# A change to a kernel

A Trainium2 kernel in raw Bass. Each change is traced through the code before it is run; then its result is given, and at the end why.

## The inputs

From the reference program:

~~~python
kernel_name = 'mk_flamingo_gated_d2_seqx_r8_421dc9'
~~~

The reference program's inputs, by name, type and shape:

~~~text
x: float32 [4, 256, 256]
ctx_1024: float32 [4, 256, 128]
mask_BxS2_bf1: bool [4, 256]
g_xattn: float32 [2]
g_ffn: float32 [2]
L0_xattn_in_proj_w: float32 [256, 128]
L0_xattn_conv_w: float32 [256, 1, 4]
L0_xattn_conv_b: float32 [256]
L0_xattn_x_proj_w: float32 [40, 256]
L0_xattn_dt_proj_w: float32 [256, 8]
L0_xattn_dt_proj_b: float32 [256]
L0_xattn_A_log: float32 [256, 16]
L0_xattn_D: float32 [256]
L0_ffn_gate_w: float32 [64, 256]
L0_ffn_wg: float32 [64, 256, 96]
L0_ffn_wu: float32 [64, 256, 96]
L0_ffn_wd: float32 [64, 96, 256]
L1_xattn_Wq: float32 [256, 2048]
L1_xattn_Wk: float32 [128, 1024]
L1_xattn_Wv: float32 [128, 1024]
L1_xattn_Wo: float32 [2048, 256]
L1_ffn_w1: float32 [1024, 256]
L1_ffn_b1: float32 [1024]
L1_ffn_ln_g: float32 [1024]
L1_ffn_ln_b: float32 [1024]
L1_ffn_w2: float32 [256, 1024]
L1_ffn_b2: float32 [256]
~~~

## The kernel

This version passes the check below. Parts that the changes do not touch are left out, as marked.

~~~python
from contextlib import ExitStack
import concourse.bass as bass
from concourse import mybir
ALU = mybir.AluOpType
ACT = mybir.ActivationFunctionType
AX = mybir.AxisListType
F32 = mybir.dt.float32
F32R = mybir.dt.float32r
BF16 = mybir.dt.bfloat16
I32 = mybir.dt.int32
U32 = mybir.dt.uint32
U8 = mybir.dt.uint8
P = 128
class Chain:
    def __init__(self, engine, sem):
        self.engine, self.sem, self.base, self.n = engine, sem, 0, 0
# ... lines 17 to 24 left out
B, L, H, DM = 4, 256, 256, 128
NT = B * L // P
NS, NCONV, DTR = 16, 4, 8
DT = H // P
E, K, CAP, I = 64, 8, 64, 96
SLOTS = E * CAP
NH, NKV, DH = 16, 8, 128
FI = 1024
# ... lines 33 to 46 left out
def build_program(nc, t, out):
    with ExitStack() as ctx:
# ... lines 49 to 51 left out
        def sem(name):
            return ctx.enter_context(nc.semaphore(name))
        ps = ctx.enter_context(nc.psum_tensor("ps", [P, 8, 512], F32))
        xrows = nc.dram_tensor("token_rows", (B * L + 1, ROW), F32, kind="Internal").ap()
        bc_rows = nc.dram_tensor("state_rows", (2 * NS, B * L), F32, kind="Internal").ap()
        eout = nc.dram_tensor("expert_out", (SLOTS + 1, H), F32, kind="Internal").ap()
        ident = sb("ident", [P, P])
        identb = sb("identb", [P, P], BF16)
        ones = sb("ones", [P, P])
        onesb = sb("onesb", [P, P], BF16)
        through = sb("through", [P, P], BF16)
        mhalf = sb("mhalf", [P, 8])
        spare_table = sb("spare_table", [P, 2])
        x = sb("x", [P, NT, H])
# ... lines 66 to 71 stand in the diff
        wtop = sb("wtop", [P, 4])
        tg = sb("tg", [P, 4])
        stats = sb("stats", [P, NT, 6])
        mv = sb("mv", [P, NT, 2])
        ve = sb("ve", [P, NT])
        rstd = sb("rstd", [P, NT])
        idx_x = sb("idx_x", [P, NG * 2], I32)
        idx_g = sb("idx_g", [P, NT * K], I32)
        mbias = sb("mbias", [P, B, L], BF16)
        alive = sb("alive", [P, B])
        wgu = sb("wgu", [P, RING, 2, GROUP, 2 * I])
        wdn = sb("wdn", [P, RING, GROUP, H])
        gwT = sb("gwT", [P, 2, E])
        pexp = sb("pexp", [P, NT, E])
        top8 = sb("top8", [P, NT, K])
        ebuf = sb("ebuf", [P, 8 * H])
        with ExitStack() as turned_scope:
            z_first = sb("z_first", [P, 2, DT * P], F32, turned_scope)
# ... lines 90 to 92 left out
        below = ebuf[:, 0:H].bitcast(BF16).rearrange("p (c e) -> p c e", c=NT)
# ... lines 94 to 97 left out
        share = ebuf[:, 6 * H:8 * H].rearrange("p (c e) -> p c e", c=NT)
        chosen = ebuf[:, 4 * H:5 * H].bitcast(BF16).rearrange("p (c e) -> p c e", c=NT)
        counts = ebuf[:, 5 * H:6 * H].bitcast(BF16).rearrange("p (c e) -> p c e", c=NT)
        def msb(name, shape, dt=F32):
            return sb(name, shape, dt, mamba_scope)
        nmax = msb("nmax", [P, 4])
        lsub = msb("lsub", [P, 4, E])
        left = msb("left", [P, 4, E])
        convw = msb("convw", [P, DT, NCONV])
        convb = msb("convb", [P, DT])
        dtw = msb("dtw", [P, DT, DTR])
        dtb = msb("dtb", [P, DT])
        alog = msb("alog", [P, DT, NS])
        amat = msb("amat", [P, DT, NS])
        dskip = msb("dskip", [P, DT])
        u = msb("u", [P, DT, B * L])
        dtv = msb("dtv", [P, DT, B * L])
        du = msb("du", [P, DT, B * L])
        sz = msb("sz", [P, NT, L])
        nmr = msb("nmr", [P, NT])
        dbu = msb("dbu", [P, 4, 512])
        brow = msb("brow", [P, BRING, 2, 512])
        hc = msb("hc", [P, 2, 512])
        low_steps, high_steps = (v[:].rearrange("p d n -> p (d n)").bitcast(BF16) for v in (u, du))
        low_steps = low_steps.rearrange("p (c q k e) -> p c q k e", c=NT, q=4, k=8)
        high_steps = high_steps.rearrange("p (k c e) -> p k c e", k=8, c=NT)
        laid = [dtv[:].rearrange("p d n -> p (d n)")[:, 392 + 512 * k:904 + 512 * k] for k in range(2)]
        hst = msb("hst", [P, 4, 512])
        xrow = hst[0:2 * NS].rearrange("p j n -> p (j n)")[:, 0:B * L]
        with ExitStack() as turned_scope:
            z_second = sb("z_second", [P, 2, DT * P], F32, turned_scope)
            c_rows = sb("c_rows", [P, NT, NS], F32, turned_scope)
        mk8 = msb("mk8", [P, B, L], U8)
        gw_nat = msb("gw_nat", [E, H])
        win = msb("win", [P, DT, DM])
        xpw = msb("xpw", [DTR + 2 * NS, H])
        xpT = msb("xpT", [P, DT, P])
        dtwT = msb("dtwT", [P, H])
# ... lines 136 to 142 stand in the diff
        def folded_pair(name):
            with ExitStack() as raw_scope:
                full = sb(f"{name}_full", [P, NH, H], F32, raw_scope)
            return full, sb(f"{name}1", [P, NH, H], F32R)
        mqk_full, mqk_low = folded_pair("mqk")
        with ExitStack() as early_scope:
            early_gate_up, early_down = [], []
            for g in range(EARLY):
                early_gate_up.append(sb(f"wgu_early{g}", [P, 2, GROUP, 2 * I], F32, early_scope))
                early_down.append(sb(f"wdn_early{g}", [P, GROUP, H], F32, early_scope))
                if g == 0:
                    sb("early_pad", [P, 120], F32, early_scope)
        mqk = [sb("mqk0", [P, NH, H], F32R), mqk_low]
        nvo = [sb("nvo0", [P, NH, H], F32R)]
# ... lines 157 to 171 left out
        results = [xn[:, 4:6, :], xn[:, 6:8, :], pexp[:].rearrange("p (q n) e -> p q (n e)", q=2)]
# ... lines 173 to 175 left out
        wq = psb("wq", [P, NKV, 2, L])
# ... lines 177 to 185 left out
        pos = spent[:, 0:NT * E].rearrange("p (c e) -> p c e", c=NT)
        iota_e, iota_slot = spent[:, 512:512 + E], spent[:, 576:576 + E]
        eid = spent[:, 640:704].bitcast(U32).rearrange("p (c k) -> p c k", c=NT)
        eidf = spent[:, 704:768].rearrange("p (c k) -> p c k", c=NT)
        over = spent[:, 768:1280].rearrange("p (c e) -> p c e", c=NT)
        hot = spent[:, 768:768 + K * E].rearrange("p (k e) -> p k e", k=K)
        slotk = spent[:, 1792:1856].rearrange("p (c k) -> p c k", c=NT)
        slotg = spent[:, 1920:1984].rearrange("p (c k) -> p c k", c=NT)
# ... lines 194 to 253 left out
        xf = xn[:, 4:6, :]
# ... lines 255 to 267 left out
        d_zero, d_kv, d_qo, d_ffn = sem("d_zero"), sem("d_kv"), sem("d_qo"), sem("d_ffn")
# ... lines 269 to 298 left out
        sp_relu, du_ready = sem("sp_relu"), sem("du_ready")
        dtraw_done, sp_exp, sp_u, sp_ln, dt_ready = (sem("dtraw_done"), sem("sp_exp"), sem("sp_u"), sem("sp_ln"),
                                                     sem("dt_ready"))
        a_ready = sem("a_ready")
        d_b = [sem(f"d_b{k}") for k in range(BRING)]
        d_c = sem("d_c")
        ve_ready, rstd_ready = sem("ve_ready"), sem("rstd_ready")
        nmr_ready, small_ready = sem("nmr_ready"), sem("small_ready")
        da_ready, pool_dbu = sem("da_ready"), sem("pool_dbu")
        scanned, hc_ready, y_added, y_read = sem("scanned"), sem("hc_ready"), sem("y_added"), sem("y_read")
        yz_ready, yT_ready, x1_ready = sem("yz_ready"), sem("yT_ready"), sem("x1_ready")
# ... lines 310 to 356 left out
        def bank(k):
            return ps[:, k, :]
# ... lines 359 to 365 left out
        def _(sp_):
            dma = sp_.dma_start
            dma(ctx_tm[:], t["ctx_1024"].rearrange("b (c p) d -> p (b c) d", p=P)).then_inc(d_ctx, 16)
            with nc.allow_non_contiguous_dma(reason="a few hundred values"):
# ... lines 370 to 376 left out
                dma(dtb[:], t["L0_xattn_dt_proj_b"].rearrange("(t p) -> p t", p=P)).then_inc(d_small, 16)
                dma(dskip[:], t["L0_xattn_D"].rearrange("(t p) -> p t", p=P)).then_inc(d_small, 16)
# ... lines 379 to 420 left out
            sp_.wait_ge(dt_ready, 2)
# ... lines 422 to 447 left out
            for hb in range(2):
                sp_.wait_ge(xn_ready, 4 * hb + 4)
                dma(xrows[512 * hb:512 * hb + 512, 0:H].rearrange("(c p) h -> p c h", p=P),
                    xn[:, 4 * hb:4 * hb + 4, :]).then_inc(d_rows, 16)
                if hb == 0:
                    sp_.wait_ge(yz_ready, 3)
# ... lines 454 to 505 left out
        def _(pool):
            chain = Chain(pool, pool_steps)
            nc.gpsimd.memset(ident[:], 0.0).then_inc(pool_steps, 1)
# ... lines 509 to 512 left out
            chain.link(nc.gpsimd.affine_select(out=ident[:], in_=ident[:], compare_op=ALU.not_equal, fill=1.0, base=0,
                                               pattern=[[-1, P]], channel_multiplier=1))
            nc.gpsimd.tensor_copy(identb[:], ident[:]).then_inc(consts_ready, 1)
# ... lines 516 to 520 left out
            nc.gpsimd.tensor_tensor(rstd[:], ve[:], mhalf[:], ALU.pow).then_inc(rstd_ready, 1)
# ... lines 522 to 529 left out
                nc.gpsimd.tensor_tensor(dbu[:, j, :], du[:, j % 2, at:at + 512], brow[:, pair % BRING, j // 2, :],
                                        ALU.mult).then_inc(pool_dbu, 1)
            def later_inputs(d):
                pool.wait_ge(dt_ready, d + 1)
                pool.wait_ge(u_ready, 4)
                nc.gpsimd.tensor_tensor(du[:, d, 512:1024], dtv[:, d, 512:1024], u[:, d, 512:1024], ALU.mult)\
                    .then_inc(du_ready, 1)
            def root(hb):
                pool.wait_ge(ve_ready, 2 + hb)
                nc.gpsimd.tensor_tensor(rstd[:, 4 * hb:4 * hb + 4], ve[:, 4 * hb:4 * hb + 4], mhalf[:, 0:4],
                                        ALU.pow).then_inc(rstd_ready, 1)
            def scale_out():
                pool.wait_ge(y_read, 1)
                for d in range(DT):
# ... lines 544 to 553 stand in the diff
                if pair in (4, 6):
                    later_inputs((pair - 4) // 2)
                if pair == NS // 2 + 1:
# ... lines 557 to 563 stand in the diff
                .then_inc(consts_ready, 1)
            nc.gpsimd.iota(iota_slot, [[CAP, E]], base=-1, channel_multiplier=0, allow_small_or_imprecise_dtypes=True)\
                .then_inc(consts_ready, 1)
            nc.gpsimd.iota(iota_tok, [[1, L]], base=0, channel_multiplier=0, allow_small_or_imprecise_dtypes=True)\
                .then_inc(consts_ready, 1)
            def take_rows(g):
                if g >= RING:
                    pool.wait_ge(hg_ready, g - RING + 1)
                for q in range(2):
                    nc.gpsimd.indirect_dma_start(
                        xe[:, g % RING, q, :], None, xrows,
                        bass.IndirectOffsetOnAxis(ap=idx_x[:, 2 * g + q:2 * g + q + 1], axis=0),
                        bounds_check=B * L, oob_is_err=False).then_inc(d_xe[g % RING], 16)
            pool.wait_ge(d_zero, 48)
# ... lines 578 to 675 left out
            tail_root(1, 1, 1)
        @block.scalar
        def _(act):
            chain = Chain(act, act_steps)
            A = nc.scalar.activation
            act.wait_ge(pool_steps, 2)
            A(spare_table[:, 0:1], ones[:, 0:1], ACT.Silu)
            act.wait_ge(zeros_ready, 2)
            for k in range(2):
                act.wait_ge(ctxT_in_psum, k + 1)
                A(ctxT[:, 2 * k:2 * k + 2, PAD:], bank(k).rearrange("p (b l) -> p b l", b=2), ACT.Copy)\
                    .then_inc(ctxT_ready, 1)
            act.wait_ge(winT_in_psum, 1)
            A(winT[:, 1, 0, :], bank(4)[:, 0:P], ACT.Copy).then_inc(winT_ready, 1)
# ... lines 690 to 707 stand in the diff
                act.wait_ge(dtraw_done, 3 + d)
                chain.link(A(sp[2 * d][:], ps[:, 2 * d:2 * d + 2, :].rearrange("p a b -> p (a b)"), ACT.Abs,
                             bias=dtb[:, d:d + 1]))
                A(sp[2 * d + 1][:], sp[2 * d][:], ACT.Exp, scale=-1.0).then_inc(sp_exp, 1)
# ... lines 712 to 720 stand in the diff
                    act.wait_ge(scanned, i - 1)
                else:
                    act.wait_ge(dt_ready, i + 1)
                A(bank(d).rearrange("p (b l) -> p b l", b=2)[:, :, 1:],
                  dtv[:, d, at:at + 512].rearrange("p (b l) -> p b l", b=2)[:, :, 1:],
                  ACT.Exp, scale=amat[:, d, n:n + 1]).then_inc(da_ready, 1)
            def take_c_rows():
                act.wait_ge(winT_in_psum, 4)
                A(c_rows[:].rearrange("p c n -> p (c n)"), bank(7)[:, 0:NT * NS], ACT.Copy).then_inc(z_copied, 1)
            def scale_turned(pair, half):
                hb, m = divmod(pair, NS // 2)
                act.wait_ge(z_in_psum, 2 * pair + half + 1)
                if half == 0:
                    wait_count(act, y_added, 4 * pair)
                    act.wait_ge(z_copied, 1)
                for q in range(2):
# ... lines 737 to 742 stand in the diff
                    .then_inc(xn_ready, 1)
            def rows_turned(hb, k):
                act.wait_ge(xnT_in_psum, 2 * hb + k + 1)
                A(dtv[:, k, 512 * hb:512 * hb + 512], bank(6 + k if hb else 5), ACT.Copy).then_inc(xnT_ready, 1)
            def exps_of(hb):
                act.wait_ge(lsub_ready, hb + 1)
                A(pexp[:, 4 * hb:4 * hb + 4, :], lsub[:], ACT.Exp).then_inc(pexp_ready, 1)
            def take_folded(n):
                g, k = n % NKV, 1 - n // NKV
                act.wait_ge(mn_done, n + 1)
                A(folded[k][:, 2 * g:2 * g + 2].rearrange("p a b -> p (a b)"), bank(n % 4), ACT.Copy)\
                    .then_inc(mn_copied, 1)
            for pair in range(PAIRS):
                decay(pair, 0)
                decay(pair, 1)
                if pair == 0:
                    take_c_rows()
                else:
                    scale_turned(pair - 1, 0)
                    scale_turned(pair - 1, 1)
                decay(pair, 2)
                if pair == NS // 2 + 4:
                    normal_rows(0)
                    normal_rows(1)
                if pair == NS // 2 + 5:
                    rows_turned(0, 0)
# ... lines 769 to 774 stand in the diff
            exps_of(0)
            for n, k in enumerate((2, 3, 0, 1)):
                act.wait_ge(kvT_in_psum, n + 1)
                dst = (wkT, wvT)[k // 2]
                A(dst[:, 4 * (k % 2):4 * (k % 2) + 4, :].rearrange("p a b -> p (a b)"), bank(n), ACT.Copy)\
                    .then_inc(kvT_ready, 1)
            take_folded(0)
            rows_turned(1, 0)
            rows_turned(1, 1)
            take_folded(1)
            take_folded(2)
            exps_of(1)
            take_folded(3)
# ... lines 788 to 790 left out
            def turned_wq(g):
# ... lines 792 to 794 left out
                A(wqT[:, g % 2].rearrange("p a b -> p (a b)"), bank(6 + g % 2), ACT.Copy).then_inc(wqT_ready, 1)
            turned_wq(0)
            for g in range(NKV):
                if g + 1 < NKV:
                    turned_wq(g + 1)
                if g == 1:
                    act.wait_ge(idx_in_psum, 1)
                    act.wait_ge(cum_read, 2)
                    A(pos, counts, ACT.Copy).then_inc(pos_ready, 1)
# ... lines 804 to 806 left out
            def turn(g):
                act.wait_ge(xeT_in_psum, g + 1)
                wait_count(act, gu_done, g - 1)
                A(xeT[:, g % 2].rearrange("p q k c -> p (q k c)"), bank(g % 2), ACT.Copy).then_inc(xeT_ready, 1)
# ... lines 811 to 815 left out
            def turned_rows(g):
                act.wait_ge(turned_h, g + 1)
                wait_count(act, down_done, g - 1)
                A(hT[:, g % 2, :], ps[0:I, 6, 0:2 * P], ACT.Copy).then_inc(hT_ready, 1)
            def take_out(g):
# ... lines 821 to 824 left out
                for q in range(2):
                    last = A(results[g % 3][:, q, :], ps[:, 4 + g % 2, H * q:H * q + H], ACT.Copy,
# ... lines 827 to 830 left out
                A(eo_hi[:, g % 2], results[g % 3], ACT.Copy).then_inc(eo_hi_ready, 1)
            def take_out_last():
# ... lines 833 to 838 left out
                for q in range(2):
                    found, share = ps[:, 4 + g % 2, H * q:H * q + H], slot_share[:, g % RING, q:q + 1]
                    A(results[g % 3][:, q, :], found, ACT.Copy, scale=share).then_inc(eo_ready, 1)
                    A(eo_hi[:, g % 2, q, :], found, ACT.Copy, scale=share).then_inc(eo_hi_ready, 1)
            def folded_high(n):
# ... lines 844 to 847 left out
                A((mqk, nvo)[k][0][:, 2 * g:2 * g + 2].rearrange("p a b c -> p (a b c)" if k == 0 else "p a b -> p (a b)"),
                  folded[k][:, 2 * g:2 * g + 2].rearrange("p a b -> p (a b)"), ACT.Copy).then_inc(mn_hi, 1)
# ... lines 850 to 864 left out
            for k in (0, 2, 1, 3):
# ... lines 866 to 868 left out
                A(dst, bank((k + 1) % 4).bitcast(BF16), ACT.Copy).then_inc(wternT_ready, 1)
            def context_high(b):
                wait_count(act, s_done, NH * (b - 1))
                A(cT[0][:, b % 2], ctxT[:, b, PAD:], ACT.Copy).then_inc(c_hi, 1)
            def context_rows(b):
                wait_count(act, av_done, NH * (b - 1))
                A(cS[:, b % 2], ctx_tm[:, 2 * b:2 * b + 2, :], ACT.Copy, scale=alive[:, b:b + 1]).then_inc(rows_ready, 1)
            def norm_high(b):
                if b == 0:
                    for j in range(2):
                        act.wait_ge(xnT3_in_psum, j + 1)
                        A(xnT3[0][:, 0, j, :], norm_out(0, j), ACT.Copy).then_inc(xnT3_hi, 1)
                    return
                act.wait_ge(xnT3_in_psum, b + 2)
                A(xnT3[0][:, b % 2].rearrange("p a b -> p (a b)"), bank(2), ACT.Copy).then_inc(xnT3_hi, 1)
            def q_high(b, h):
# ... lines 885 to 887 left out
                A(qT[0][:, h % 2], query_out(i), ACT.Copy).then_inc(q_hi, 1)
            def exps(b, h):
# ... lines 890 to 892 left out
                for tt in range(2):
                    last = A(pr[:, h % 2, tt, :], sneg[:, h % 2, tt, :], ACT.Exp, scale=-1.0,
                             bias=smin[:, h % 2, tt:tt + 1], accum_out=psum_[:, h % 2, tt:tt + 1])
                last.then_inc(p_exp, 1)
            def turned_p(b, h):
# ... lines 898 to 900 left out
                A(pT[:, h % 2].rearrange("p a b -> p (a b)"), bank(4), ACT.Copy).then_inc(pT_ready, 1)
            def o_high(b, h):
# ... lines 903 to 905 left out
                A(oT[0][:, h % 2], bank(3 + 2 * (h % 2))[:, 0:L], ACT.Copy).then_inc(o_hi, 1)
            def preload(at, function):
                A(spare_act[:, at:at + 1], mhalf[:, 0:1], function)
            def turned(f):
                act.wait_ge(f_qT_in_psum, f + 1)
                A(xqT, bank(2).bitcast(BF16)[:, 0:2 * H], ACT.Copy).then_inc(f_qT, 1)
# ... lines 912 to 918 left out
            def deviations(f, k):
                act.wait_ge(f_mean, 2 * TURNED + f + 1)
                act.wait_ge(f_act, 6 * f + 2 + k)
                A(squared, hbuf[:, k, :], ACT.Square, bias=fmean[:, k:k + 1], accum_out=fdev[:, k:k + 1])\
# ... lines 923 to 927 left out
            def turned_hidden(f, k):
                act.wait_ge(f_hqT_in_psum, 2 * f + k + 1)
                A(hqT[:, FI * k:FI * k + FI], bank(7 - 5 * k).bitcast(BF16), ACT.Copy).then_inc(f_hqT, 1)
            def tail_turned(k):
                act.wait_ge(f_qT_in_psum, B + k)
                A(xqT[:, H * k:H * k + H], bank(k).bitcast(BF16)[:, 0:H], ACT.Copy).then_inc(f_qT, 1)
# ... lines 934 to 938 left out
            def tail_gelu(k, n):
                act.wait_ge(f_gated, 2 * B - 2 + 2 * k + n + 1)
                part = hbuf[:, k, 512 * n:512 * n + 512]
                A(part, part, ACT.Gelu, scale=0.5, accum_out=fhalf[:, k, n:n + 1]).then_inc(f_act, 1)
            def tail_deviation(k):
                act.wait_ge(f_mean, 2 * TURNED + B + k)
                act.wait_ge(f_act, 6 * B - 6 + 3 * k + 2)
                A(squared, hbuf[:, k, :], ACT.Square, bias=fmean[:, k:k + 1], accum_out=fdev[:, k:k + 1])\
# ... lines 947 to 951 left out
            def tail_rounded(n):
                act.wait_ge(f_scaled, 2 * B - 2 + n + 1)
                A(hq[:, 512 * n:512 * n + 512], hbuf[:, 0, 512 * n:512 * n + 512], ACT.Copy, bias=-MAGIC)\
                    .then_inc(f_hq, 1)
            def tail_turned_hidden(n):
                act.wait_ge(f_hqT_in_psum, 2 * B - 2 + n + 1)
                A(hqT[:, 512 * n:512 * n + 512], bank(5 - 3 * n).bitcast(BF16)[:, 0:512], ACT.Copy).then_inc(f_hqT, 1)
# ... lines 959 to 1040 left out
        def _(pe):
# ... lines 1042 to 1046 left out
            for k in range(2):
                for j in range(4):
                    last = pe.transpose(ps[:, k, P * j:P * j + P], ctx_tm[:, 4 * k + j, :], ident[:])
                last.then_inc(ctxT_in_psum, 1)
            pe.wait_ge(d_win, 32)
            pe.transpose(ps[:, 4, 0:P], win[:, 1, :], ident[:]).then_inc(winT_in_psum, 1)
            pe.wait_ge(zeros_ready, 3)
            for k in range(NCONV):
                last = pe.transpose(ps[:, 5, P * k:P * k + P], wink[:, 0, k, :], ident[:])
# ... lines 1056 to 1070 left out
            for d in range(DT):
                pe.transpose(ps[:, 4, n_x * d:n_x * d + n_x], xpw[:, P * d:P * d + P], ident[0:n_x, 0:n_x])
            for d in range(DT):
                pe.transpose(ps[0:DTR, 5, P * d:P * d + P], dtw[:, d, :], ident[:])
            for d in range(2):
                last = pe.transpose(ps[:, 6, E * d:E * d + E], gw_nat[:, P * d:P * d + P], ident[0:E, 0:E])
# ... lines 1077 to 1079 left out
            for hb in range(2):
                for d in range(DT):
                    pe.wait_ge(u_ready, 2 * hb + d + 1)
                    last = pe.matmul(bank(4 + hb), xpT[:, d, :], u[:, d, 512 * hb:512 * hb + 512],
                                     start=(d == 0), stop=(d == 1))
                last.then_inc(xdbl_done, 1)
            for hb in range(2):
                pe.wait_ge(dtlow_ready, hb + 1)
                for d in range(DT):
                    pe.matmul(bank(2 * d + hb), dtwT[32:32 + DTR, P * d:P * d + P],
                              dtlow[32:32 + DTR, 512 * hb:512 * hb + 512], start=True, stop=True)\
                        .then_inc(dtraw_done, 1)
            for c in range(NT):
                for d in range(DT):
# ... lines 1094 to 1104 stand in the diff
                pe.wait_ge(z_copied, 2 * pair + 1)
                for half in range(2):
                    for q in range(2):
                        for d in range(DT):
                            at = DT * P * half + P * q
                            last = pe.transpose(bank(6 + half)[:, DT * P * q + P * d:DT * P * q + P * d + P],
                                                hst[:, 2 + d, at:at + P], ident[:])
                    last.then_inc(z_in_psum, 1)
            def turn_back(pair):
                pe.wait_ge(z_copied, 2 * pair + 3)
                for d in range(DT):
                    for c in range(4):
                        done = pe.matmul(bank(2 + d)[:, P * c:P * c + P],
                                         (z_first, z_second)[c // 2][:, c % 2, P * d:P * d + P], ident[:],
                                         start=False, stop=(pair == NS // 2 - 1 and c == 3))
                    done.then_inc(y_added, 1)
            def keep_busy(k, count):
                for _ in range(count):
                    pe.transpose(ps[:, k, 0:P], ident[:], ident[:])
            def turn_out(hb, b):
                pe.wait_ge(yz_ready, 2 * hb + 1)
                if hb == 0:
                    wait_count(pe, x1_ready, b)
                for lt in range(2):
                    for d in range(DT):
                        last = pe.transpose(ps[:, 4 + b if hb else 5, H * lt + P * d:H * lt + P * d + P],
                                            u[:, d, 512 * hb + L * b + P * lt:512 * hb + L * b + P * lt + P], ident[:])
                last.then_inc(yT_ready, 1)
            def turn_normal(hb, k):
# ... lines 1134 to 1136 left out
                for c in (2 * k, 2 * k + 1):
                    pe.wait_ge(xn_ready, 4 * hb + c + 1)
                    for d in range(2):
                        last = pe.transpose(ps[:, 6 + k if hb else 5, H * (c % 2) + P * d:H * (c % 2) + P * d + P],
                                            xn[:, 4 * hb + c, P * d:P * d + P], ident[:])
                last.then_inc(xnT_in_psum, 1)
            def logits_of(hb):
                pe.wait_ge(xnT_ready, 2 * hb + 2)
                for c in range(4):
                    for d in range(2):
                        last = pe.matmul(ps[:, 4 if hb else 5, E * c:E * c + E],
                                         dtv[:, c // 2, 512 * hb + L * (c % 2) + P * d:][:, 0:P], gwT[:, d, :],
# ... lines 1149 to 1155 left out
            def cumulate(hb):
# ... lines 1157 to 1160 left out
                for c in range(4 * hb, 4 * hb + 4):
                    for e in range(4 * hb, c + 1):
                        last = pe.matmul(ps[:, 5, E * (c % 4):E * (c % 4) + E], (through if c == e else onesb)[:],
                                         chosen[:, e, :], start=(hb == 0 and e == 0),
                                         stop=(c == e and (hb == 0 or c == NT - 1)))
                last.then_inc(cum_in_psum, 1)
            def count(hb):
# ... lines 1168 to 1172 left out
                for q in range(4):
                    for c in range(4 * hb, 4 * hb + 4):
                        done = pe.matmul(ps[:, 4, P * q:P * q + P], low_steps[:, c, q].rearrange("p k e -> p (k e)"),
                                         high_steps[:, :, c, 16 * q:16 * q + 16], start=False, stop=(q == 3 and c == NT - 1))
# ... lines 1177 to 1187 left out
            def turn_kv(n):
                k = (2, 3, 0, 1)[n]
                src = (wk, wvv)[k // 2]
                for j in range(4):
                    at = P * (4 * (k % 2) + j)
                    last = pe.transpose(ps[:, n, P * j:P * j + P], src[:, at:at + P], ident[:])
# ... lines 1194 to 1198 left out
                    last = pe.matmul(ps[:, g % 4, L * hh:L * hh + L], wvT[:, g, :], wo[:, 2 * g + hh, :],
                                     start=True, stop=True)
                last.then_inc(mn_done, 1)
            for pair in range(PAIRS - 1):
                if pair == NS // 2:
                    turn_states(pair)
                add_out(pair, 0)
                if pair != NS // 2:
                    turn_states(pair)
                add_out(pair, 1)
                if pair == NS // 2 + 1:
                    turn_out(0, 0)
                if pair == NS // 2 + 4:
                    turn_normal(0, 0)
# ... lines 1213 to 1218 stand in the diff
                    turn_normal(0, 1)
            for j in range(4):
                add_out(PAIRS - 1, j)
            pe.wait_ge(d_kv, 32)
            turn_kv(0)
            turn_kv(1)
            keep_busy(4, 12)
            turn_out(1, 0)
            turn_out(1, 1)
            turn_kv(2)
            turn_kv(3)
            cumulate(0)
            pe.wait_ge(d_qo, WEIGHT_PARTS)
            fold_out(0)
# ... lines 1233 to 1247 left out
            def turn_wq(g):
                if g > 1:
                    pe.wait_ge(wqT_ready, g - 1)
                for hh in range(2):
                    for j in range(2):
                        last = pe.transpose(ps[:, 6 + g % 2, L * hh + P * j:L * hh + P * j + P],
                                            wq[:, g, j, P * hh:P * hh + P], ident[:])
# ... lines 1255 to 1270 left out
            def turn_rows(g):
                pe.wait_ge(d_xe[g % RING], 32 * (g // RING + 1))
                wait_count(pe, xeT_ready, g - 1)
                for q in range(2):
                    for k in range(2):
                        last = pe.transpose(ps[:, g % 2, 2 * P * q + P * k:2 * P * q + P * k + P],
                                            xe[:, g % RING, q, k:H:2], ident[:])
# ... lines 1278 to 1292 left out
            def turn_h(g):
                pe.wait_ge(hg_ready, g + 1)
                wait_count(pe, hT_ready, g)
                for q in range(2):
                    last = pe.transpose(ps[0:I, 6, P * q:P * q + P], hg[:, g % 2, q, :], ident[:])
# ... lines 1298 to 1321 left out
            def turn_ternary(k):
# ... lines 1323 to 1325 left out
                for j in range(8):
                    if k < 2:
                        part, at = src[:, H * j + P * k:H * j + P * k + P], P * j
                    else:
                        part = src[:, FI * (j % 2) + P * (4 * (k - 2) + j // 2):][:, 0:P]
                        at = H * (j // 2) + P * (j % 2)
                    last = pe.transpose(bank((k + 1) % 4).bitcast(BF16)[:, at:at + P], part, identb[:])
# ... lines 1333 to 1355 left out
            for k in range(24):
                pe.transpose(ps[:, 4 + k % 2, 0:P], ident[:], ident[:])
# ... lines 1358 to 1361 left out
            def turn_xn3(b):
# ... lines 1363 to 1367 left out
                for j in range(2):
                    for cc in range(2):
                        last = pe.transpose(norm_out(b, j)[:, P * cc:P * cc + P],
                                            xn[:, cc, P * j:P * j + P], ident[:])
# ... lines 1372 to 1397 left out
            def turn_p(b, h):
# ... lines 1399 to 1401 left out
                for st in range(2):
                    for tt in range(2):
                        last = pe.transpose(ps[:, 4, L * st + P * tt:L * st + P * tt + P],
                                            pn[:, h % 2, tt, P * st:P * st + P], ident[:])
# ... lines 1406 to 1489 left out
            def tail_out(k, first=0, end=FT):
                pe.wait_ge((o_ready, x3_ready)[k], (NH * B, B + 1)[k])
                for j in range(first, end):
# ... lines 1493 to 1545 left out
            tail_turn_hidden(0, 1)
            tail_out(0, 0, FT // 2)
            tail_turn_hidden(1, 0)
            tail_turn_hidden(1, 1)
            tail_out(0, FT // 2, FT)
            tail_out(1)
        @block.vector
        def _(dve):
            V = nc.vector
            chain = Chain(dve, dve_steps)
            V.memset(zeros[:], 0.0).then_inc(zeros_ready, 1)
            V.memset(ctxT[:, :, 0:PAD], 0.0).then_inc(zeros_ready, 1)
            chain.step(V.memset(xpT[:], 0.0))
            dve.wait_ge(d_win, 32)
# ... lines 1560 to 1570 stand in the diff
                                                      total[:, :, back:], ALU.mult, ALU.add))
                V.scalar_tensor_tensor(total[:, :, PAD:], found[:, :, 0:L - PAD], convw[:, 1, 0:1],
                                       total[:, :, PAD:], ALU.mult, ALU.add).then_inc(taps_done, 1)
# ... lines 1574 to 1579 stand in the diff
            chain.wait()
            for c in range(NT):
                chain.step(V.bn_aggr(mv[:, c, :], stats[:, c, :]))
# ... lines 1583 to 1590 stand in the diff
            V.tensor_copy(xpT[:, :, 0:2 * NS], small[:, :, DTR:])
# ... lines 1592 to 1598 stand in the diff
                dve.wait_ge(xdbl_done, hb + 1)
                V.tensor_copy(dtlow[32:32 + DTR, 512 * hb:512 * hb + 512], bank(4 + hb)[32:32 + DTR, :])\
                    .then_inc(dtlow_ready, 1)
            V.tensor_copy(xrow, xdbl[0:2 * NS, :]).then_inc(dtlow_ready, 1)
            dve.wait_ge(d_mask, 16)
            chain.link(V.tensor_copy(mbias[:], mk8[:]))
# ... lines 1605 to 1615 stand in the diff
            chain.wait()
            for d in range(DT):
# ... lines 1618 to 1629 stand in the diff
            def scan(pair, j):
                i = 4 * pair + j
                dve.wait_ge(da_ready, i + 1)
                dve.wait_ge(pool_dbu, i + 1)
                if pair and j < 2:
                    dve.wait_ge(hc_ready, 2 * pair + j - 1)
                elif pair:
                    dve.wait_ge(z_in_psum, 2 * pair)
                V.tensor_tensor_scan(state(pair, j), bank(j % 2), dbu[:, j, :], 0.0, ALU.mult, ALU.add)\
                    .then_inc(scanned, 1)
            def read_out(pair, j):
                dve.wait_ge(scanned, 4 * pair + j + 1)
                if j < 2:
                    dve.wait_ge(d_b[pair % BRING], 32 * (pair // BRING + 1))
                    wait_count(dve, y_added, 4 * pair + j - 3)
                else:
                    dve.wait_ge(d_c, 16)
# ... lines 1647 to 1659 stand in the diff
                    .then_inc(nmr_ready, 1)
            def add_scan(hb, b):
                dve.wait_ge(yT_ready, 2 * hb + b + 1)
                dve.wait_ge(small_ready, 2)
                part = x[:, 4 * hb + 2 * b:4 * hb + 2 * b + 2, :].rearrange("p c h -> p (c h)")
                V.scalar_tensor_tensor(part, bank(4 + b if hb else 5), tg[:, 0:1], part, ALU.mult, ALU.add)\
                    .then_inc(x1_ready, 1)
            def spread_stats(hb):
                dve.wait_ge(x1_ready, 2 * hb + 2)
                for c in range(4 * hb, 4 * hb + 4):
                    chain.step(V.bn_stats(stats[:, c, :], x[:, c, :]))
                chain.wait()
                for c in range(4 * hb, 4 * hb + 4):
                    chain.step(V.bn_aggr(mv[:, c, :], stats[:, c, :]))
# ... lines 1674 to 1718 left out
            def picks_of_slots():
                V.memset(none_b, 0.0)
                V.tensor_reduce(own_pick, ident[:].rearrange("p (b e) -> p e b", e=16), AX.X, ALU.add)
                V.tensor_reduce(pair_pick, ident[:].rearrange("p (b j e) -> p j b e", b=8, j=8), AX.XY, ALU.add)
                V.memset(owned.rearrange("p (q k) -> p q k", q=4)[:, :, 0:1], 0.0)
                chain.link(V.tensor_reduce(slot_pick.rearrange("p (e b) -> p e b", e=2),
                                           ident[:].rearrange("p (b j e) -> p e b j", b=8, j=8), AX.X, ALU.add))
# ... lines 1726 to 1738 left out
                    for e in range(2):
                        last = V.tensor_tensor(to[:, :, e], rows[:, :, 1 - k:9 - k].unsqueeze(3).to_broadcast([P, 4, 8, 8]),
                                               pick[:, 8 * e:8 * e + 8].unsqueeze(1).unsqueeze(1)
                                               .to_broadcast([P, 4, 8, 8]), ALU.mult)
                    last.then_inc(steps_ready, 1)
            def slot_indices():
                dve.wait_ge(idx_in_psum, 2)
                V.tensor_copy(idx_x[:], ps[:, 5, 0:E // 2]).then_inc(idx_x_ready, 1)
                V.tensor_copy(slot_tok, ps[:, 5, 0:E // 2]).then_inc(idx_x_ready, 1)
            for pair in range(PAIRS - 1):
                scan(pair, 0)
                scan(pair, 1)
                read_out(pair, 0)
                if pair == NS // 2 + 2:
# ... lines 1753 to 1760 stand in the diff
                if pair == NS // 2 + 3:
                    means_of_half()
                read_out(pair, 1)
            pair = PAIRS - 1
            scan(pair, 0)
            scan(pair, 1)
            read_out(pair, 0)
            scan(pair, 2)
            read_out(pair, 1)
            scan(pair, 3)
            lower_logits(0)
# ... lines 1772 to 1781 stand in the diff
            add_scan(1, 1)
            spread_stats(1)
            picks_of_slots()
            dve.wait_ge(rstd_ready, 3)
            for c in range(4, NT):
                V.tensor_scalar(xn[:, c, :], x[:, c, :], mv[:, c, 0:1], rstd[:, c:c + 1],
                                ALU.subtract, ALU.mult).then_inc(xn_ready, 1)
            cum_out(0)
            steps_of_half(0)
            lower_logits(1)
            tops(1)
            choose(1)
            shares(1)
# ... lines 1795 to 1798 left out
            def choice_ids():
                for c in range(2, NT):
# ... lines 1801 to 1803 left out
            def choice_slots():
# ... lines 1805 to 1807 left out
                chain.link(V.tensor_tensor(pos, pos, iota_slot.unsqueeze(1).to_broadcast([P, NT, E]), ALU.add))
# ... lines 1809 to 1816 left out
            def choice_indices():
                chain.wait()
                chain.link(V.tensor_scalar(slotg[:, 2:], slotk[:, 2:], float(SLOTS), None, ALU.min))
                V.tensor_copy(idx_g[:, 2 * K:].rearrange("p (c k) -> p c k", c=NT - 2), slotg[:, 2:])\
# ... lines 1821 to 1885 left out
            for g in range(NG):
# ... lines 1887 to 1900 left out
                if g >= NT:
                    folded_low(g - NT)
# ... lines 1903 to 1936 left out
            def norm3(b):
# ... lines 1938 to 1942 left out
                for cc in range(2):
                    last = V.tensor_scalar(xn[:, cc, :], x[:, 2 * b + cc, :], mv[:, cc, 0:1], rstd3[:, cc:cc + 1],
# ... lines 1945 to 2154 left out
            def tail_gated(k, n):
                dve.wait_ge(f_silu, 2 * B - 2 + 2 * k + n + 1)
                part = hbuf[:, k, 512 * n:512 * n + 512]
                V.scalar_tensor_tensor(part, tanhs[k][:, 512 * n:512 * n + 512], 1.0, part, ALU.add, ALU.mult)\
# ... lines 2159 to 2195 left out
            def tail_rounded(k, n):
                dve.wait_ge(f_back, tail_at["s", k])
                dve.wait_ge(f_act, 6 * B + k + 1)
                part = hbuf[:, k, 512 * n:512 * n + 512]
                V.tensor_scalar(part, part, fqs[:, 1, k:k + 1], MAGIC, ALU.mult, ALU.add).then_inc(f_scaled, 1)
# ... lines 2201 to 2388 left out
~~~

## The check

Each version is built for the chip and then run in the instruction-level simulator with its race detector on. The run must end, and the outputs must be finite and agree with the reference within bounds. A version can fail by a data race, a semaphore race, a deadlock, NaN or inf, wrong values, a read of memory that it has not written, or a refusal by the build. The simulator fills memory that was never written with NaN and refuses most reads of bytes that still belong to an earlier tile.

## Change 1, to the kernel above

~~~diff
--- before.py
+++ after.py
@@ -66,6 +66,7 @@
         with ExitStack() as place_scope:
             place = sb("place", [P, 2, 2, L], F32R, place_scope)
         xn = sb("xn", [P, NT, H])
+        skips = xn[:, 6, :].rearrange("p (d e) -> p d e", d=DT)
         ctxT = sb("ctxT", [P, B, PAD + L])
         ctx_tm = sb("ctx_tm", [P, NT, DM])
         gates = sb("gates", [P, 4])
@@ -136,7 +137,6 @@
         wink = msb("wink", [P, DT, NCONV, DM])
         zeros = msb("zeros", [1, ROW])
         winT = msb("winT", [P, DT, NCONV, P])
-        rest = msb("rest", [P, B * L])
         dtlow = msb("dtlow", [P, B * L])
         sp = [msb(f"sp{k}", [P, B * L]) for k in range(4)]
         mamba_scope.close()
@@ -544,10 +544,6 @@
                     yz = u[:, d, 0:512].rearrange("p (b l) -> p b l", b=2)
                     last = nc.gpsimd.tensor_tensor(yz, yz, sz[:, d:4:2, :], ALU.mult)
                 last.then_inc(yz_ready, 1)
-            def scale_first():
-                pool.wait_ge(y_read, 2)
-                yz = u[:, 0, 512:1024].rearrange("p (b l) -> p b l", b=2)
-                nc.gpsimd.tensor_tensor(yz, yz, sz[:, 4:8:2, :], ALU.mult).then_inc(yz_ready, 1)
             for pair in range(PAIRS):
                 for j in range(4):
                     drive(pair, j)
@@ -557,7 +553,6 @@
                     scale_out()
                 if pair == NS // 2 + 3:
                     root(0)
-            scale_first()
             root(1)
             pool.wait_ge(kvT_in_psum, 4)
             nc.gpsimd.iota(iota_e, [[1, E]], base=0, channel_multiplier=0, allow_small_or_imprecise_dtypes=True)\
@@ -690,18 +685,24 @@
             act.wait_ge(winT_in_psum, 2)
             A(winT[:, 0], bank(5).rearrange("p (k e) -> p k e", k=NCONV), ACT.Copy).then_inc(winT_ready, 1)
             act.wait_ge(d_small, 144)
-            def gate_rows(hb):
-                for c in range(4 * hb, 4 * hb + 4):
+            def gate_rows(first, last):
+                act.wait_ge(nmr_ready, 1)
+                act.wait_ge(rstd_ready, 1)
+                for c in range(first, last):
                     A(sz[:, c, :], x[:, c, :], ACT.Silu, scale=rstd[:, c:c + 1], bias=nmr[:, c:c + 1])
-            for hb in range(2):
+            def convolved(hb):
                 act.wait_ge(conv_done, 2 + hb + 1)
                 A(u[:, 0, 512 * hb:512 * hb + 512], bank(hb), ACT.Silu, bias=convb[:, 0:1]).then_inc(u_ready, 1)
+            def tapped(hb):
                 act.wait_ge(taps_done, hb + 1)
                 A(u[:, 1, 512 * hb:512 * hb + 512], du[:, 1, 512 * hb:512 * hb + 512], ACT.Silu,
                   bias=convb[:, 1:2]).then_inc(u_ready, 1)
-                act.wait_ge(nmr_ready, 1)
-                act.wait_ge(rstd_ready, 1)
-                gate_rows(hb)
+            convolved(0)
+            tapped(0)
+            convolved(1)
+            gate_rows(0, 2)
+            tapped(1)
+            gate_rows(2, NT)
             A(tg[:], gates[:], ACT.Tanh).then_inc(small_ready, 1)
             A(amat[:], alog[:], ACT.Exp).then_inc(small_ready, 1)
             for d in range(DT):
@@ -712,9 +713,9 @@
             for d in range(DT):
                 act.wait_ge(sp_u, d + 1)
                 A(dtv[:, d], sp[2 * d][:], ACT.Ln).then_inc(sp_ln, 1)
-                A((rest, dtlow)[d][:], ps[:, 2 * d:2 * d + 2, :].rearrange("p a b -> p (a b)"), ACT.Relu,
-                  bias=dtb[:, d:d + 1]).then_inc(sp_relu, 1)
-            act.wait_ge(a_ready, 3)
+                raw = ps[:, 2 * d:2 * d + 2, :].rearrange("p a b -> p (a b)")
+                A(raw, raw, ACT.Relu, bias=dtb[:, d:d + 1]).then_inc(sp_relu, 1)
+            act.wait_ge(a_ready, 4)
             def decay(pair, j):
                 i, d, n, at = 4 * pair + j, j % 2, 2 * (pair % (NS // 2)) + j // 2, 512 * (pair // (NS // 2))
                 if i > 1:
@@ -737,6 +738,11 @@
                     last = A((z_first, z_second)[half][:, q, :], bank(6 + half)[:, DT * P * q:DT * P * q + DT * P], ACT.Copy,
                              scale=c_rows[:, 4 * hb + 2 * half + q, 2 * m + 1:2 * m + 2])
                 last.then_inc(z_copied, 1)
+            def sums_out():
+                act.wait_ge(y_added, 32)
+                for d in range(DT):
+                    last = A(u[:, d, 0:512], bank(2 + d), ACT.Copy)
+                last.then_inc(y_read, 1)
             def normal_rows(c):
                 act.wait_ge(nmr_ready, 2)
                 A(xn[:, c, :], x[:, c, :], ACT.Identity, scale=rstd[:, c:c + 1], bias=nmr[:, c:c + 1])\
@@ -769,6 +775,8 @@
                 if pair == NS // 2 + 6:
                     rows_turned(0, 1)
                 decay(pair, 3)
+                if pair == NS // 2:
+                    sums_out()
                 if pair == NS // 2 + 4:
                     normal_rows(2)
                     normal_rows(3)
@@ -1094,11 +1102,17 @@
                     last = pe.matmul(bank(7)[:, NS * c:NS * c + NS], u[:, d, P * c:P * c + P], xpT[:, d, NS:2 * NS],
                                      start=(d == 0), stop=(d == 1))
             last.then_inc(winT_in_psum, 1)
+            def add_skip(hb, d):
+                pe.matmul(bank(2 + d), skips[:, d], u[:, d, 512 * hb:512 * hb + 512], start=(hb == 0), stop=False)
+            pe.wait_ge(a_ready, 1)
+            pe.wait_ge(dt_ready, 2)
+            add_skip(0, 0)
+            add_skip(0, 1)
             def add_out(pair, j):
                 if pair == NS // 2 and j == 0:
                     pe.wait_ge(y_read, 1)
                 pe.wait_ge(hc_ready, 2 * pair + j + 1)
-                pe.matmul(bank(2 + j % 2), ident[:], hc[:, j % 2, :], start=(pair % (NS // 2) == 0),
+                pe.matmul(bank(2 + j % 2), ident[:], hc[:, j % 2, :], start=(pair == NS // 2),
                           stop=(pair == PAIRS - 1 and j > 1)).then_inc(y_added, 1)
             def turn_states(pair):
                 pe.wait_ge(scanned, 4 * pair + 4)
@@ -1213,6 +1227,8 @@
                 if pair == NS // 2 + 6:
                     logits_of(0)
                 turn_back(pair)
+                if pair in (NS // 2 + 3, NS // 2 + 5):
+                    add_skip(1, (pair - NS // 2 - 3) // 2)
                 if pair == NS // 2 + 1:
                     turn_out(0, 1)
                 if pair == NS // 2 + 4:
@@ -1560,11 +1576,13 @@
             for k in range(NCONV):
                 last = V.tensor_scalar(wink[:, 0, k, :], win[:, 0, :], convw[:, 0, k:k + 1], None, ALU.mult)
             last.then_inc(zeros_ready, 1)
-            def taps(hb):
+            def taps(hb, between):
                 dve.wait_ge(conv_done, hb + 1)
                 found = bank(2 + hb).rearrange("p (b l) -> p b l", b=2)
                 total = du[:, 1, 512 * hb:512 * hb + 512].rearrange("p (b l) -> p b l", b=2)
                 chain.link(V.tensor_scalar(total, found, convw[:, 1, PAD:PAD + 1], None, ALU.mult))
+                if between:
+                    between()
                 for k in range(PAD - 1, 0, -1):
                     back = PAD - k
                     chain.link(V.scalar_tensor_tensor(total[:, :, back:], found[:, :, 0:L - back], convw[:, 1, k:k + 1],
@@ -1574,6 +1592,7 @@
             def means_out():
                 dve.wait_ge(rstd_ready, 1)
                 V.scalar_tensor_tensor(nmr[:], mv[:, :, 0], -1.0, rstd[:], ALU.mult, ALU.mult).then_inc(nmr_ready, 1)
+            taps(0, None)
             dve.wait_ge(d_x, 16)
             for c in range(NT):
                 chain.step(V.bn_stats(stats[:, c, :], x[:, c, :]))
@@ -1583,8 +1602,6 @@
             chain.wait()
             V.tensor_scalar(ve[:], mv[:, :, 1], EPS, None, ALU.add).then_inc(ve_ready, 1)
             chain.wait()
-            taps(0)
-            means_out()
             dve.wait_ge(winT_in_psum, 3)
             n_x = DTR + 2 * NS
             small = ps[:, 4, 0:DT * n_x].rearrange("p (d r) -> p d r", d=DT)
@@ -1592,7 +1609,7 @@
             V.tensor_copy(xpT[:, :, 32:32 + DTR], small[:, :, 0:DTR])
             V.tensor_copy(dtwT[32:32 + DTR, :], ps[0:DTR, 5, 0:H])
             V.tensor_copy(gwT[:], ps[:, 6, 0:2 * E].rearrange("p (d e) -> p d e", d=2)).then_inc(smallT_ready, 1)
-            taps(1)
+            taps(1, means_out)
             dve.wait_ge(d_small, 144)
             xdbl = ps[:, 4:6, :].rearrange("p a b -> p (a b)")
             for hb in range(2):
@@ -1605,11 +1622,13 @@
             chain.link(V.tensor_reduce(alive[:], mbias[:], AX.X, ALU.max))
             V.tensor_scalar(mbias[:], mbias[:], -1.0, -MASKED, ALU.add, ALU.mult).then_inc(mask_ready, 1)
             dve.wait_ge(small_ready, 2)
+            for d in range(DT):
+                last = V.tensor_scalar(skips[:, d], ident[:], dskip[:, d:d + 1], None, ALU.mult)
+            last.then_inc(a_ready, 1)
             V.tensor_scalar(amat[:], amat[:], -1.0, None, ALU.mult).then_inc(a_ready, 1)
             for d in range(DT):
                 dve.wait_ge(sp_exp, d + 1)
                 V.tensor_scalar(sp[2 * d][:], sp[2 * d + 1][:], 1.0, None, ALU.add).then_inc(sp_u, 1)
-            for d in range(DT):
                 dve.wait_ge(sp_u, d + 1)
                 chain.step(V.scalar_tensor_tensor(sp[2 * d + 1][:], sp[2 * d][:], -1.0, sp[2 * d + 1][:],
                                                   ALU.add, ALU.subtract))
@@ -1618,12 +1637,13 @@
                 dve.wait_ge(sp_ln, d + 1)
                 chain.link(V.tensor_tensor(dtv[:, d], dtv[:, d], sp[2 * d + 1][:], ALU.subtract))
                 dve.wait_ge(sp_relu, d + 1)
-                V.tensor_tensor(dtv[:, d], dtv[:, d], (rest, dtlow)[d][:], ALU.add).then_inc(dt_ready, 1)
+                V.tensor_tensor(dtv[:, d], dtv[:, d], ps[:, 2 * d:2 * d + 2, :].rearrange("p a b -> p (a b)"), ALU.add)\
+                    .then_inc(dt_ready, 1)
+                dve.wait_ge(dt_ready, d + 1)
                 if d == 0:
                     for k in range(2):
                         V.memset(bank(k).rearrange("p (b l) -> p b l", b=2)[:, :, 0:1], 0.0).then_inc(a_ready, 1)
                 dve.wait_ge(u_ready, 4)
-                dve.wait_ge(dt_ready, d + 1)
                 V.tensor_tensor(du[:, d, 0:512], dtv[:, d, 0:512], u[:, d, 0:512], ALU.mult).then_inc(du_ready, 1)
             def state(pair, j):
                 return bank(4 + j) if j == 0 or (j == 1 and pair < NS // 2 + 2) else hst[:, j, :]
@@ -1647,13 +1667,12 @@
                     dve.wait_ge(y_added, 4 * pair + j - 1)
                 V.tensor_tensor(hc[:, j % 2, :], state(pair, j), c_even[pair % BRING] if j < 2 else c_last, ALU.mult)\
                     .then_inc(hc_ready, 1)
-            def sum_up(hb):
-                dve.wait_ge(y_added, 32 * (hb + 1))
+            def gate_out():
+                dve.wait_ge(y_added, 64)
                 for d in range(DT):
-                    part = u[:, d, 512 * hb:512 * hb + 512]
-                    last = V.scalar_tensor_tensor(part, part, dskip[:, d:d + 1], bank(2 + d), ALU.mult, ALU.add)
-                    if hb or d:
-                        last.then_inc(y_read, 1)
+                    yz = u[:, d, 512:1024].rearrange("p (b l) -> p b l", b=2)
+                    V.tensor_tensor(yz, bank(2 + d).rearrange("p (b l) -> p b l", b=2), sz[:, 4 + d:8:2, :], ALU.mult)\
+                        .then_inc(yz_ready, 1)
             def means_of_half():
                 dve.wait_ge(rstd_ready, 2)
                 V.scalar_tensor_tensor(nmr[:, 0:4], mv[:, 0:4, 0], -1.0, rstd[:, 0:4], ALU.mult, ALU.mult)\
@@ -1753,8 +1772,6 @@
                     add_scan(0, 0)
                 scan(pair, 2)
                 scan(pair, 3)
-                if pair == NS // 2:
-                    sum_up(0)
                 if pair == NS // 2 + 2:
                     add_scan(0, 1)
                     spread_stats(0)
@@ -1772,10 +1789,7 @@
             read_out(pair, 2)
             read_out(pair, 3)
             tops(0)
-            sum_up(1)
-            dve.wait_ge(y_read, 3)
-            yz = u[:, 1, 512:1024].rearrange("p (b l) -> p b l", b=2)
-            V.tensor_tensor(yz, yz, sz[:, 5:8:2, :], ALU.mult).then_inc(yz_ready, 1)
+            gate_out()
             choose(0)
             shares(0)
             add_scan(1, 0)
~~~

### Trace

1. Hunks in order.
 - `skips` names `xn[:, 6, :]` as [P, 2, 128].
 - `rest` (4096 B per partition) goes, so `dtlow` and `sp[0..3]` move down.
 - Pool loses `scale_first` (one `y_read` wait, one `yz_ready` increment).
 - ACT reorders `gate_rows` around `convolved` and `tapped`.
 - Relu now writes in place over PSUM banks 0-1 and 2-3, and the `a_ready` wait goes 3 to 4.
 - ACT gains `sums_out` (banks 2, 3 into `u[:, d, 0:512]`, one `y_read`), called at pair 8.
 - PE gains `add_skip` into banks 2, 3, and `start` in `add_out` changes.
 - DVE: `taps(0)` moves ahead of the statistics, `means_out` goes inside `taps(1)`, `skips` is written, the softplus loops merge, and the add reads PSUM.
 - `sum_up` becomes `gate_out`, with two `yz_ready` increments.

2. ACT/DVE start-up. Is there a cycle? DVE runs `taps(0)` on `conv_done` 1. Before it, DVE has given `zeros_ready` 3, which PE waits for ahead of `wink`. The convolution lines of PE are left out, but their printed successors show no need of the statistics. ACT order is u 1 (`conv_done` 3), u 2 (`taps_done` 1), u 3 (`conv_done` 4), then `nmr_ready` 1, `rstd_ready` 1, then `taps_done` 2. DVE gives `nmr_ready` inside `taps(1)` after its first instruction, waiting only for Pool's `rstd_ready`, which follows `ve_ready` 1. No ACT step is needed between, so there is no cycle. PE waits `u_ready` for 2*hb+d+1 = 1, 2, 3, 4, and the increments come in that order: hb0 d0, hb0 d1, hb1 d0, hb1 d1.

3. Softplus. DVE, per d: `sp_exp` d+1, write `sp[2d]`, increment `sp_u`, wait `sp_u` d+1, then the correction. ACT issues both Exp before its first Ln, so d = 0 on DVE needs nothing that ACT withholds. Ln and the correction both only read `sp[2d]`.

4. Relu in PSUM. Can `A(raw, raw, ACT.Relu)` overwrite what Abs still reads? ACT has waited `sp_u` d+1, which follows `sp_exp`, which follows the linked Abs. The write is fp32, a 4-byte dtype, as the Trainium skill's PSUM page demands of ScalarE. DVE then adds `dtv` (SBUF) and `ps` (PSUM): one PSUM tensor input, which that page permits. Banks: for d = 0 DVE reads 0-1 while ACT may run Relu on 2-3, so they are disjoint. The `V.memset(bank(k)...)` on banks 0-1 follows `dve.wait_ge(dt_ready, d + 1)`, now moved ahead of it. ACT's first `decay` into banks 0, 1 follows `a_ready` 4.

5. `a_ready` count: skips 1, `amat` 1, two memsets, total 4. All come from DVE in order, so 4 includes `amat`. PE's wait for 1 is met first by the `skips` increment alone.

6. Who writes `skips` before PE reads? DVE, from `ident` and `dskip`. `dskip` follows `d_small` 144. DVE had no direct wait for `ident`, which Pool writes. It has passed `winT_in_psum` 3, and those transposes on PE used `ident`, so Pool's write precedes transitively. The slice lies 6144 B into `xn`; `place` shares only the first 4096 B of that address. Later writers of `xn[:, 6]` on DVE come after `gate_out`, hence after `y_added` 64.

7. Accumulation groups. `add_skip(0, d)` has start=True on banks 2, 3 after `dt_ready` 2, when DVE has read banks 2-3 for the last time. `add_out(0, j)` then has start False. For the second half, `start=(pair == NS // 2)` is true only for pair 8, j = 0, 1: one start per bank. `add_skip(1, 0)` at pair 11 and `add_skip(1, 1)` at pair 13 have start False, so they add. The last `add_out` is at pair 15. One matmul per half and bank carries the skip; with a diagonal stationary operand, out[m, n] = dskip[m]·u[m, n], matching the removed `scalar_tensor_tensor`.

8. `sums_out` on ACT at pair 8 waits `y_added` 32. Does PE get there? Four increments per pair over pairs 0-7 give 32; the last two come from `turn_back(7)`, which waits `z_copied` 17. ACT has given 1 + 2·8 = 17 after `scale_turned(7, 1)`, run in pair 8 before `decay(8, 2)`. PE's pair 8 starts with `turn_states(8)`, needing `scanned` 36. That needs `da_ready` 36, from `decay(8, 3)`, which precedes `sums_out`. Then `add_out(8, 0)` waits `y_read` 1, given by `sums_out`. The DVE scans of pair 8 need `z_in_psum` 16, from `turn_states(7)`, and `y_added` at most 29. So the loop moves on. Bank 2 and 3 reads end before PE's new starts.

9. `u[:, d, 0:512]` written by ACT: its readers were PE's early matmuls and `add_skip(0)`, before `y_added` 32 in PE order, and DVE's `du` product, before the scans behind that count. Pool's `scale_out` waits `y_read` 1, whose only increment is now on ACT's last copy.

10. `gate_out`: `y_added` is 60 after pair 14 and 64 after the four of pair 15. Both skips precede. `sz[:, 4 + d:8:2, :]` gives rows 4, 6 and 5, 7, the removed slices. DVE's `small_ready` 2 orders it after ACT's `gate_rows`. `yz_ready` is 1 from Pool plus 2 = 3, as `turn_out(1, ...)` and SP require. `turn_out(0, ...)` waits 1; DVE's increments come only after `y_added` 64, so after that wait. Does PE overwrite banks 2, 3 too early? `turn_kv(0)` and `turn_kv(1)` use banks 0, 1; `turn_kv(2)` comes after `turn_out(1, 0)` has seen 3.

11. Removed waits: `root(1)` still waits `ve_ready` 3. No printed wait remains for `y_read` 2 or 3.

12. The moved addresses: `dtlow` and `sp` each sit 4096 B lower, over former softplus buffers. Every one has its last read before `dt_ready` 2, and the printed `sp_.wait_ge(dt_ready, 2)` guards DMAs. Lines naming each later tile's exact overlap are left out; nothing printed shows an access released earlier.

13. Weighing: no count, bank or order disagreed. The riskiest new access is PE's `skips` product into banks 2, 3 beside DVE's last read of them, closed by `pe.wait_ge(dt_ready, 2)`. Second is the `u` write by ACT, closed by `act.wait_ge(y_added, 32)`. The forecast is that the check will be passed, with the unseen overlaps of the shifted buffers as the remaining doubt.

Verdict before the run: it passes the check (chance of passing: 84 in 100).

### Result

The version passed the check. It also gave the right result on a Trainium2 chip.

## Why change 1 passed

A near version failed with a data race:

~~~text
RaceCondition: Single-core race (core 0)
READ(skips) without proper synchronization with prior op WRITE(wq) that updates d_qo to 80, but this READ only waited on d_qo >= 48. The prior op is SDMA packets on HWDGE queue of SP (qSPDynamicHW) engines 0,1,2,3,4,5,6,7,8,9,10,11,12,13,14,15 (#61 on engine 0).
Prior Instruction I-140 :  SP DMACopy out=[dt.float32@wq_set:[[4096, 128], [512, 4], [1, 256]]] in=[dt.float32@in_L1_xattn_Wq_set:[[2048, 128], [256, 4], [1, 256]]] queue=qSPDynamicHW mode=Copy oob_is_err=True cce_op=AluOpType.bypass single_packet=False ant_dge_precooked=True  update:S[d_qo]+=16
[cut]
~~~

From that version to this one:

~~~diff
--- before.py
+++ after.py
@@ -67,4 +67,5 @@
             place = sb("place", [P, 2, 2, L], F32R, place_scope)
         xn = sb("xn", [P, NT, H])
+        skips = xn[:, 6, :].rearrange("p (d e) -> p d e", d=DT)
         ctxT = sb("ctxT", [P, B, PAD + L])
         ctx_tm = sb("ctx_tm", [P, NT, DM])
@@ -136,5 +137,4 @@
         wink = msb("wink", [P, DT, NCONV, DM])
         zeros = msb("zeros", [1, ROW])
-        skips = msb("skips", [P, DT, P])
         winT = msb("winT", [P, DT, NCONV, P])
         dtlow = msb("dtlow", [P, B * L])
~~~

The place that could most easily break is the storage of `skips`. The tile is written once by DVE and read late: `add_skip(1, d)` runs at pairs 11 and 13, long after `add_skip(0, d)`. So its bytes must stay untouched through most of the scan.

The line that keeps this right is `skips = xn[:, 6, :].rearrange("p (d e) -> p d e", d=DT)`. `xn` is a tile outside `mamba_scope`. The first printed later write of `xn[:, 6, :]` is the DVE loop `for c in range(4, NT)`, issued after `gate_out`, whose `dve.wait_ge(y_added, 64)` follows both late skip products on PE.

The near version used `skips = msb("skips", [P, DT, P])`, inside the scope that `mamba_scope.close()` releases to later tiles. The message names that pair: a read of `skips` against I-140, SP's DMA into `wq`, which raises `d_qo` to 80 while the reader had waited only for 48. The reading instruction is likely one of the late `add_skip(1, d)` matmuls. `sp_.wait_ge(dt_ready, 2)` would not cover such a read; the SP lines before that DMA are left out.

The rule, from the message and the code: released bytes need every last read ordered before the next tile's write.

The trace in hindsight. The forecast was right. Step 6 decided it: it places the slice 6144 B into `xn`, past the 4096 B of `place`, and puts the later writers after `gate_out`. Recounted, "for the last time" in step 7 holds only for the softplus reads, since `gate_out` reads banks 2 and 3 again.

Step 13 ranked another access as riskiest, the banks 2 and 3 product, and passed over the lifetime of `skips` that the near run broke. Step 6 did not ask what would follow had the tile stood in `mamba_scope`.

Step 2 leans on left-out convolution lines, and step 12 on unprinted overlaps of the shifted buffers. The result settles that doubt for the simulator; the right result on a chip agrees but proves no order there.

To carry over. When a change adds a late read of a tile, check that the tile's scope outlives that read, or that the DMA reusing its bytes is ordered after it; a guard sized for the scope's earlier last reads does not cover the new one.
